# A change to a kernel

A Trainium2 kernel in Tile for eight cores. Each change is traced through the code before it is run; then its result is given, and at the end why.

## The inputs

From the reference program:

~~~python
kernel_name = 'mk_prb_d1_jaxref_r8_3ebd5c'
~~~

The reference program's inputs, by name, type and shape, before any split over the cores:

~~~text
L0_attn_hidden_states: bfloat16 [16, 512, 128]
L0_attn_Wq: bfloat16 [128, 128]
L0_attn_bq: bfloat16 [128]
L0_attn_Wk: bfloat16 [128, 128]
L0_attn_bk: bfloat16 [128]
L0_attn_Wv: bfloat16 [128, 128]
L0_attn_bv: bfloat16 [128]
L0_attn_Wo: bfloat16 [128, 128]
L0_attn_bo: bfloat16 [128]
L0_attn_rel_k: bfloat16 [41, 8]
L0_attn_rel_v: bfloat16 [41, 8]
L0_ffn_g1: bfloat16 [128]
L0_ffn_g2: bfloat16 [128]
L0_ffn_Wq: bfloat16 [128, 128]
L0_ffn_Wkc: bfloat16 [32, 128]
L0_ffn_Wvc: bfloat16 [32, 128]
L0_ffn_Wo: bfloat16 [128, 128]
L0_ffn_Wr: bfloat16 [8, 128]
L0_ffn_expert_bias: bfloat16 [8]
L0_ffn_sW1: bfloat16 [128, 128]
L0_ffn_sW2: bfloat16 [128, 128]
L0_ffn_sW3: bfloat16 [128, 128]
L0_ffn_eW1: bfloat16 [8, 128, 128]
L0_ffn_eW2: bfloat16 [8, 128, 128]
L0_ffn_eW3: bfloat16 [8, 128, 128]
~~~

## The kernel

This version passes the check below.

~~~python
import numpy as np
import ml_dtypes
import concourse.tile as tile
import concourse.bass as bass
from concourse import mybir
F32 = mybir.dt.float32
F32R = mybir.dt.float32r
BF = mybir.dt.bfloat16
AF = mybir.ActivationFunctionType
OP = mybir.AluOpType
AX = mybir.AxisListType
BIG = 1e30
def input_shard_spec():
    return {"L0_attn_hidden_states": (("core_a", "core_b", "hbm"), None, None)}
def _consts():
    c = {}
    c["ident"] = np.eye(128)
    sel = np.zeros((128, 16, 32)); mr0 = np.zeros((128, 16, 32))
    for o in range(128):
        sel[o, o // 8, o % 8] = 1
        mr0[o, o // 8, 8:24] = 1
    c["sel"] = sel.reshape(128, 512); c["mr0"] = mr0.reshape(128, 512)
    ind = np.zeros((4, 32, 512)); mq = np.zeros((4, 32, 512))
    kk = np.arange(512)
    mq[:, :8] = 1 / np.sqrt(8.0)
    for i in range(16):
        ind[:, 8 + i] = kk < 32 * i - 19
        mq[:, 8 + i] = (kk // 32 == i) / np.sqrt(8.0)
    ind[:, 24] = 1
    c["ind"] = ind.reshape(128, 512); c["mq"] = mq.reshape(128, 512)
    ohk = np.zeros((128, 70))
    for x in range(70):
        ohk[np.clip(x - 50, -20, 20) + 20, x] += 1
        ohk[40, x] -= 1
    c["ohk"] = ohk
    ohv = np.zeros((128, 512))
    for m in range(275):
        ohv[np.clip(m - 127, -20, 20) + 20, m] += 1
        ohv[40, m] -= 1
    for m in range(148):
        ohv[np.clip(m - 147, -20, 20) + 20, 275 + m] += 1
        ohv[0, 275 + m] -= 1
    c["ohv"] = ohv
    mbd = np.zeros((4, 4, 8, 32)); seli = np.zeros((4, 4, 8, 4, 32))
    for j in range(4):
        mbd[:, j, :, 3 - j::4] = 1
    for i in range(4):
        for d in range(8):
            seli[i, :, d, i, d] = 1
    c["mbd"] = mbd.reshape(128, 32); c["seli"] = seli.reshape(128, 128)
    return c
def kernel(tc, ins, outs):
    nc = tc.nc
    V, A, G, T = nc.vector, nc.scalar, nc.gpsimd, nc.tensor
    def full(t):
        return t[tuple(slice(None) for _ in t.shape)]
    A_ = lambda n: full(ins["L0_attn_" + n])
    F_ = lambda n: full(ins["L0_ffn_" + n])
    x = A_("hidden_states")
    cs = _consts()
    names = ["ident", "sel", "mr0", "ind", "ohk", "ohv", "mbd", "seli"]
    offs, w = {}, 0
    for n in names:
        offs[n] = (w, cs[n].shape[1]); w += cs[n].shape[1]
    cb_d = nc.inline_tensor(np.concatenate([cs[n] for n in names], 1).astype(ml_dtypes.bfloat16), name="cb")
    cf_d = nc.inline_tensor(np.concatenate([cs["ident"], cs["mq"]], 1).astype(np.float32), name="cf")
    from contextlib import ExitStack
    RT32 = float(np.sqrt(32.0))
    with ExitStack() as es:
        P1 = es.enter_context(tc.sbuf_pool(name="p1", bufs=1))
        PA = es.enter_context(tc.sbuf_pool(name="pa", bufs=2))
        DP = es.enter_context(tc.tile_pool(name="dp", bufs=1, space=bass.MemoryType.DRAM))
        cur, kept = {}, {}
        def once(pool, shape, dt, name, **k):
            if name not in kept:
                kept[name] = pool.tile(shape, dt, name=name, **k)
            return kept[name]
        def ring(shape, dt=F32, name="S"):
            return cur["ps"].tile(shape, dt, name=name, tag="S", bufs=cur["nS"])
        def misc(shape, dt=F32, name="M"):
            return cur["ps"].tile(shape, dt, name=name, tag="M", bufs=cur["nM"])
        def avb(shape, name):
            return cur["ps"].tile(shape, F32, name=name, tag="AV", bufs=1)
        def mm(out, lhsT, rhs, start, stop=True, **k):
            T.matmul(out, lhsT=lhsT, rhs=rhs, start=start, stop=stop, skip_group_check=True, **k)
        cur.update(ps=es.enter_context(tc.psum_pool(name="ps", bufs=1)), nS=2, nM=3)
        def natural(t, b):
            return t[:, 512 * b:512 * b + 512].rearrange("d (p t) -> d t p", t=4)
        X = P1.tile([128, 8, 128], BF, name="X")
        for b in range(2):
            (nc.scalar if b else nc.sync).dma_start(out=X[:, 4 * b:4 * b + 4, :], in_=x[b].rearrange("(p q) e -> p q e", q=4))
        CF = P1.tile([128, 640], F32, name="CF")
        CB = P1.tile([128, w], BF, name="CB")
        C = {n: CB[:, offs[n][0]:offs[n][0] + offs[n][1]] for n in names}
        ID, IDF, MQ = C["ident"], CF[:, 0:128], CF[:, 128:640]
        def load(ap, shape, name, eng=nc.sync):
            t = P1.tile(shape, BF, name=name)
            eng.dma_start(out=t[:], in_=ap)
            return t
        nc.scalar.dma_start(out=CF[:], in_=cf_d[:, :])
        nc.scalar.dma_start(out=CB[:], in_=cb_d[:, :])
        fWq = load(F_("Wq"), [128, 128], "fWq")
        fWkc = load(F_("Wkc"), [32, 128], "fWkc")
        g12 = P1.tile([128, 2], BF, name="g12")
        nc.sync.dma_start(out=g12[:, 0:1], in_=F_("g1").unsqueeze(1))
        fWvc = load(F_("Wvc"), [32, 128], "fWvc")
        fWo = load(F_("Wo"), [128, 128], "fWo")
        aWq = load(A_("Wq"), [128, 128], "aWq")
        aWk = load(A_("Wk"), [128, 128], "aWk")
        cols = P1.tile([128, 4], BF, name="cols")
        rk, rv = A_("rel_k"), A_("rel_v")
        rkt, rvt = rk.tensor, rv.tensor
        nc.sync.dma_start(out=cols[:, 2:3], in_=bass.AP(rkt, 0, [[0, 16], [1, 8], [1, 1]]))
        nc.sync.dma_start(out=cols[:, 3:4], in_=bass.AP(rkt, 320, [[0, 16], [1, 8], [1, 1]]))
        nc.sync.dma_start(out=cols[:, 0:1], in_=A_("bq").unsqueeze(1))
        nc.sync.dma_start(out=cols[:, 1:2], in_=A_("bk").unsqueeze(1))
        rk41 = load(rk, [41, 8], "rk41")
        rv41 = load(rv, [41, 8], "rv41")
        bvb = P1.tile([128, 128], BF, name="bvb")
        nc.sync.dma_start(out=bvb[:], in_=A_("bv").partition_broadcast(128))
        rvb = P1.tile([128, 2, 8], BF, name="rvb")
        nc.sync.dma_start(out=rvb[:], in_=bass.AP(rvt, 0, [[0, 128], [320, 2], [1, 8]]))
        bob = P1.tile([128, 128], BF, name="bob")
        nc.sync.dma_start(out=bob[:], in_=A_("bo").partition_broadcast(128))
        nc.sync.dma_start(out=g12[:, 1:2], in_=F_("g2").unsqueeze(1))
        fWr = load(F_("Wr"), [8, 128], "fWr")
        ebb = P1.tile([128, 8], BF, name="ebb")
        nc.sync.dma_start(out=ebb[:], in_=F_("expert_bias").partition_broadcast(128))
        WvT = P1.tile([128, 128], BF, name="WvT")
        WoT = P1.tile([128, 128], BF, name="WoT")
        for t, ap in ((WvT, A_("Wv")), (WoT, A_("Wo"))):
            nc.sync.dma_start_transpose(out=t[:].unsqueeze(1), in_=ap)
        WT = {}
        for n in ("1", "3", "2"):
            t = WT[n] = P1.tile([128, 9, 128], BF, name="WT" + n)
            nc.sync.dma_start_transpose(out=t[:, 0:8, :].rearrange("p e f -> p (e f)").unsqueeze(1), in_=F_("eW" + n).rearrange("e f d -> (e f) d"))
            nc.sync.dma_start_transpose(out=t[:, 8:9, :], in_=F_("sW" + n))
        QK = P1.tile([128, 2, 4, 512], BF, name="QK", tag="u2")
        wsrc = P1.tile([128, 512], BF, name="wsrc")
        V.memset(wsrc[:], 0.0)
        def warm(n, rhs):
            pj = ring([128, 512])
            for _ in range(n):
                mm(pj[:], wsrc[:, 0:128], rhs, True)
        warm(16, wsrc[:])
        neg = P1.tile([128, 16], F32, name="neg")
        G.memset(neg[:], -0.5)
        wup = P1.tile([128, 1], F32, name="wup")
        A.activation(out=wup[:], in_=neg[:, 0:1], func=AF.Exp)
        zf = P1.tile([128, 128], F32, name="zf")
        G.memset(zf[:], 0.0)
        G.memset(zf[:, 64:96], 1.0)
        VF = P1.tile([128, 8, 64], F32R, name="VF")
        V.tensor_copy(out=VF[:, :, 32:64], in_=zf[:, 64:96].unsqueeze(1).to_broadcast([128, 8, 32]))
        negc = P1.tile([128, 1], F32, name="negc")
        G.memset(negc[:], -35.0)
        rkrep = P1.tile([41, 4, 32], BF, name="rkrep")
        TB = P1.tile([128, 4, 70], BF, name="TB")
        rwt = [P1.tile([128, 4, 4, 101], BF, name=f"rw{i}") for i in range(2)]
        NRS = 3
        rst = [P1.tile([128, 16 * 288 + 96], BF, name=f"rs{i}") for i in range(NRS)]
        st = P1.tile([128, 8, 6], F32, name="st")
        mv = P1.tile([128, 8, 2], F32, name="mv")
        vv = P1.tile([128, 2, 2, 4], F32, name="vv")
        nmr = P1.tile([128, 8], F32, name="nmr")
        xnb = P1.tile([128, 8, 128], BF, name="xnb", tag="xnb")
        nx = P1.tile([128, 8, 128], F32, name="nx")
        g12f = P1.tile([128, 2], F32, name="g12f")
        nh = P1.tile([128, 1024], BF, name="nh")
        nl = P1.tile([128, 1024], BF, name="nl")
        U = P1.tile([128, 2048], BF, name="U", tag="ev1")
        xnT, WqTx, WkTx = U[:, 0:1024], U[:, 1024:1536], U[:, 1536:2048]
        SELQ = P1.tile([128, 512], BF, name="SELQ")
        D = P1.tile([128, 1], F32, name="D")
        WqfT = P1.tile([128, 128], BF, name="WqfT")
        WkfT = P1.tile([128, 4, 32], BF, name="WkfT")
        WvfT = P1.tile([128, 32], BF, name="WvfT")
        lastc = [None]
        def fproj(b, k, dst):
            cl = slice(512 * b, 512 * b + 512)
            wt = WkfT[:].rearrange("p a b -> p (a b)") if k else WqfT[:]
            pq = misc([128, 512])
            mm(pq[:], wt, nh[:, cl], True, False)
            mm(pq[:], wt, nl[:, cl], False)
            lastc[0] = A.copy(out=dst[:, 2 * k, :], in_=pq[:])
            V.tensor_tensor(out=dst[:, 2 * k + 1, :], in0=pq[:], in1=dst[:, 2 * k, :], op=OP.subtract)
        def fvals(b, dst):
            pv = misc([128, 4, 32])
            for t in range(4):
                cl = slice(512 * b + t * 128, 512 * b + t * 128 + 128)
                mm(pv[:, t, :], nh[:, cl], WvfT[:], t == 0, False)
                mm(pv[:, t, :], nl[:, cl], WvfT[:], False)
            V.tensor_copy(out=dst[:, :, 0:32], in_=pv[:])
        pws, ptrs = [], [misc([128, 4, 128]) for _ in range(2)]
        def stats(b):
            sl = slice(4 * b, 4 * b + 4)
            for t in range(4 * b, 4 * b + 4):
                V.bn_stats(out=st[:, t, :], in_=X[:, t, :])
            for t in range(4 * b, 4 * b + 4):
                V.bn_aggr(out=mv[:, t, :], in_=st[:, t, :])
            V.tensor_scalar(out=vv[:, b, 0, :], in0=mv[:, sl, 1], scalar1=1e-5, scalar2=None, op0=OP.add)
            V.tensor_scalar(out=vv[:, b, 1, :], in0=mv[:, sl, 1], scalar1=1.0 + 1e-6, scalar2=1e-11, op0=OP.mult, op1=OP.add)
            vf = vv[:, b].rearrange("p a b -> p (a b)")
            pws.append(G.tensor_tensor(out=vf, in0=vf, in1=neg[:, 0:8], op=OP.pow))
        def normed(b, ts):
            for t in ts:
                V.tensor_scalar(out=nx[:, 4 * b + t, :], in0=X[:, 4 * b + t, :], scalar1=mv[:, 4 * b + t, 0:1],
                                scalar2=vv[:, b, 1, t:t + 1], op0=OP.subtract, op1=OP.mult)
                T.transpose(ptrs[b][:, t, :], nx[:, 4 * b + t, :], IDF)
        def high(b):
            A.activation(out=natural(nh, b), in_=ptrs[b][:], func=AF.Identity, scale=g12f[:, 0:1])
        def low(b):
            V.scalar_tensor_tensor(out=natural(nl, b), in0=ptrs[b][:], scalar=g12f[:, 0:1], in1=natural(nh, b), op0=OP.mult, op1=OP.subtract)
        with tc.manual_schedule(engines={mybir.EngineType.DVE}):
            stats(0)
            stats(1)
            pw0 = pws[1]
            normed(0, range(4))
            V.tensor_copy(out=g12f[:, 0:1], in_=g12[:, 0:1])
            high(0)
            ptw = misc([128, 8, 128], BF)
            T.transpose(ptw[:, 1, 0:32], fWkc[:], ID[0:32, 0:32])
            T.transpose(ptw[:, 0, :], fWq[:], ID)
            T.transpose(ptw[:, 2, 0:32], fWvc[:], ID[0:32, 0:32])
            V.tensor_copy(out=WkfT[:], in_=ptw[:, 1, 0:32].unsqueeze(1).to_broadcast([128, 4, 32]))
            V.tensor_copy(out=WqfT[:], in_=ptw[:, 0, :])
            V.tensor_copy(out=WvfT[:], in_=ptw[:, 2, 0:32])
            for b in range(2):
                V.scalar_tensor_tensor(out=nmr[:, 4 * b:4 * b + 4], in0=mv[:, 4 * b:4 * b + 4, 0], scalar=-1.0, in1=vv[:, b, 0, :],
                                       op0=OP.mult, op1=OP.mult)
            normed(1, range(2))
            low(0)
            normed(1, range(2, 4))
            fproj(0, 1, QK[:, 0])
            fproj(0, 0, QK[:, 0])
            high(1)
            low(1)
            cf = P1.tile([128, 2], F32, name="cf_")
            V.tensor_copy(out=cf[:], in_=cols[:, 2:4])
            V.tensor_tensor(out=D[:], in0=cf[:, 0:1], in1=cf[:, 1:2], op=OP.subtract)
            V.scalar_tensor_tensor(out=SELQ[:], in0=C["mr0"], scalar=D[:], in1=C["sel"], op0=OP.mult, op1=OP.add)
        WofT = P1.tile([128, 128], F32, name="WofT")
        WrT = P1.tile([128, 8], BF, name="WrT")
        bqk = P1.tile([128, 8], F32, name="bqk")
        Qn = P1.tile([128, 2, 4, 512], BF, name="Qn")
        Kn = P1.tile([128, 2, 4, 512], BF, name="Kn")
        MT = P1.tile([128, 128 * 8], BF, name="MT")
        MR = P1.tile([128, 160], BF, name="MR")
        ML = P1.tile([128, 160], BF, name="ML")
        Va = P1.tile([128, 16, 17, 16], BF, name="Va")
        BV = P1.tile([128, 2, 16, 8], F32, name="BV")
        xn = nx
        RS = {}
        def late_memsets():
            with tc.issue_after(pw0.ins):
                late_memsets_()
        def late_memsets_():
            G.memset(rkrep[:], 0.0)
            G.memset(TB[:], 0.0)
            for i in range(2):
                G.memset(rwt[i][:], 0.0)
            for i in range(2):
                G.memset(cpad[i][:], 0.0)
            G.memset(rst[0][:], 0.0)
            G.memset(Va[:], 0.0)
            G.memset(Va[:, :, 0:16, 8:9], 1.0)
            for i in range(1, NRS):
                G.memset(rst[i][:], 0.0)
            for t in range(8):
                G.tensor_scalar(out=xn[:, t, :], in0=X[:, t, :], scalar1=mv[:, t, 0:1], scalar2=vv[:, t // 4, 0, t % 4:t % 4 + 1],
                                op0=OP.subtract, op1=OP.mult)
        def xnt(b):
            ptb = misc([128, 4, 128], BF)
            with tc.issue_after(lastc[0].ins):
                for t in range(4 * b, 4 * b + 4):
                    A.activation(out=xnb[:, t, :], in_=X[:, t, :], func=AF.Identity, scale=vv[:, b, 0, t % 4:t % 4 + 1], bias=nmr[:, t:t + 1])
            for t in range(4 * b, 4 * b + 4):
                T.transpose(ptb[:, t % 4, :], xnb[:, t, :], ID)
            V.tensor_copy(out=natural(xnT, b), in_=ptb[:])
        def selw():
            pwk = misc([128, 512])
            mm(pwk[:], aWk[:], C["sel"], True)
            A.copy(out=WkTx[:], in_=pwk[:])
            pwq = misc([128, 512])
            mm(pwq[:], aWq[:], SELQ[:], True)
            V.tensor_copy(out=WqTx[:], in_=pwq[:])
        def selb():
            pb = misc([128, 16])
            for hg in range(4):
                mm(pb[:, hg:hg + 1], SELQ[:, hg * 128:hg * 128 + 128], cols[:, 0:1], hg == 0)
            for hg in range(4):
                mm(pb[:, 4 + hg:5 + hg], C["sel"][:, hg * 128:hg * 128 + 128], cols[:, 1:2], False, False)
                mm(pb[:, 4 + hg:5 + hg], C["sel"][:, hg * 128:hg * 128 + 128], cols[:, 3:4], False)
            V.tensor_copy(out=bqk[:], in_=pb[:, 0:8])
        def qk(b, hg, k):
            pq = misc([128, 512])
            mm(pq[:], (WkTx if k else WqTx)[:, hg * 128:hg * 128 + 128], xnT[:, b * 512:b * 512 + 512], True)
            if k:
                V.scalar_tensor_tensor(out=Kn[:, b, hg, :], in0=pq[:], scalar=bqk[:, 4 + hg:5 + hg], in1=C["ind"], op0=OP.add, op1=OP.add)
            else:
                V.scalar_tensor_tensor(out=Qn[:, b, hg, :], in0=pq[:], scalar=bqk[:, hg:hg + 1], in1=MQ, op0=OP.add, op1=OP.mult)
        def reltabs():
            V.tensor_copy(out=rkrep[:, :, 0:8], in_=rk41[:].unsqueeze(1).to_broadcast([41, 4, 8]))
            pt_ = misc([128, 70])
            mm(pt_[:], rkrep[:].rearrange("p a b -> p (a b)"), C["ohk"][0:41, :], True)
            for g in range(4):
                V.tensor_copy(out=TB[32 * g:32 * g + 32, g, :], in_=pt_[32 * g:32 * g + 32, :])
            pf_ = misc([128, 4, 8])
            for m in range(4):
                mm(pf_[:, m, :], C["ohv"][0:41, m * 128:m * 128 + 128], rv41[:], m == 0)
            ft = P1.tile([128, 4, 8], BF, name="ft")
            V.tensor_copy(out=ft[:], in_=pf_[:])
            fd = DP.tile([512, 8], BF, name="fd")
            nc.sync.dma_start(out=fd[:].rearrange("(m p) d -> p m d", p=128), in_=ft[:])
            fdt = fd[:].tensor
            nc.sync.dma_start(out=MT[:], in_=bass.AP(fdt, 0, [[8, 128], [1, 1024]]))
            nc.sync.dma_start(out=MR[:], in_=bass.AP(fdt, 128 * 8, [[8, 128], [1, 160]]))
            nc.sync.dma_start(out=ML[:], in_=bass.AP(fdt, 275 * 8, [[8, 128], [1, 160]]))
        def wts1():
            p_ = misc([128, 4, 128], BF)
            T.transpose(p_[:, 1, :], fWo[:], ID)
            T.transpose(p_[:, 3, 0:8], fWr[:], ID[0:8, 0:8])
            V.tensor_copy(out=WofT[:], in_=p_[:, 1, :])
            V.tensor_copy(out=WrT[:], in_=p_[:, 3, 0:8])
            for v in range(2):
                V.tensor_tensor(out=BV[:, v], in0=bvb[:].rearrange("p (h d) -> p h d", d=8),
                                in1=rvb[:, v, :].unsqueeze(1).to_broadcast([128, 16, 8]), op=OP.add)
        def vals(b):
            pvv = misc([128, 4, 128])
            for t in range(4):
                mm(pvv[:, t, :], xnT[:, (4 * b + t) * 128:(4 * b + t) * 128 + 128], WvT[:], t == 0)
            for v in range(2):
                V.tensor_tensor(out=Va[:, 8 * b + v:8 * b + 8:2, 0:16, 0:8], in0=pvv[:].rearrange("p t (h d) -> p t h d", d=8),
                                in1=BV[:, v].unsqueeze(1).to_broadcast([128, 4, 16, 8]), op=OP.add)
        def near(b, hg, qt):
            u = 4 * b + hg
            rw = rwt[u % 2]
            pr_ = misc([128, 280])
            mm(pr_[:], Qn[:, b, hg, qt * 128:qt * 128 + 128], TB[:].rearrange("p a b -> p (a b)"), True)
            V.tensor_copy(out=rw[:, qt, :, 0:70], in_=pr_[:].rearrange("p (a b) -> p a b", a=4))
            if qt == 3:
                rd = once(DP, [128, 1616], BF, f"rd{u}")
                nc.sync.dma_start(out=rd[:], in_=rw[:].rearrange("p a b c -> p (a b c)"))
                rs = RS[u] = rst[u % NRS]
                rsv = rs[:, 0:16 * 288].rearrange("p (a c) -> p a c", c=288)
                for i in range(4):
                    src = bass.AP(rd[:].tensor, 32 * i * 1616 + 31, [[1615, 32], [101, 16], [1, 70]])
                    nc.sync.dma_start(out=rsv[32 * i:32 * i + 32, :, 96 + 32 * i + 13:96 + 32 * i + 83], in_=src)
        from functools import partial as F
        qcs, cms = {}, {}
        cpad = [P1.tile([128, 4, 4, 32], BF, name=f"cpad{i}") for i in range(2)]
        subs = {}
        def sub_a(u, g):
            b, hg = u // 4, u % 4
            if g == 0:
                cms[u] = PA.tile([128, 4, 4], F32, name="cm")
            s = subs[u, g] = misc([128, 4, 96])
            for qt in range(4):
                q0 = qt * 128
                lo = min(max(q0 - 32, 0), 320)
                mm(s[:, qt, :], Qn[32 * g:32 * g + 32, b, hg, q0:q0 + 128], Kn[32 * g:32 * g + 32, b, hg, lo:lo + 192:2], qt == 0, False)
        def sub_b(u, g):
            rs, s = RS[u], subs[u, g]
            for qt in range(4):
                q0 = qt * 128
                lo = min(max(q0 - 32, 0), 320)
                k0, k1 = max(q0 - 32, 0), min(q0 + 160, 512)
                base = (qt * 4 + g) * 288 + 96 + k0 - q0 + 32
                mm(s[:, qt, (k0 - lo) // 2:(k1 - lo) // 2], ID, rs[:, base:base + k1 - k0:2], False)
            V.tensor_reduce(out=cms[u][:, :, g], in_=s[:], axis=AX.X, op=OP.max)
        def neg_c(u, off):
            V.tensor_scalar(out=cpad[u % 2][:, :, :, 24], in0=cms[u][:], scalar1=-1.0, scalar2=-off, op0=OP.mult, op1=OP.add)
        def set_c(u):
            b, hg = u // 4, u % 4
            cp = cpad[u % 2]
            pc_ = misc([128, 4, 128])
            for qt in range(4):
                mm(pc_[:, qt, :], cp[:, qt].rearrange("p a b -> p (a b)"), ID, qt == 0)
            qc = qcs[u] = PA.tile([128, 512], BF, name="qc")
            V.tensor_tensor(out=qc[:], in0=pc_[:].rearrange("p a b -> p (a b)"), in1=Qn[:, b, hg, :], op=OP.add)
        NR = lambda u, q: F(near, 0, u, q)
        pre = [F(fvals, 0, VF[:, 0:4]), F(xnt, 0), selw, wts1, selb, F(fproj, 1, 1, QK[:, 1]), F(qk, 0, 0, 0), late_memsets, reltabs, F(fproj, 1, 0, QK[:, 1])]
        pre += [NR(0, 0), NR(0, 1), F(fvals, 1, VF[:, 4:8]), NR(0, 2), NR(0, 3), F(qk, 0, 0, 1), F(qk, 0, 1, 0)]
        pre += [NR(1, 0), NR(1, 1), NR(1, 2), NR(1, 3), F(qk, 0, 1, 1)]
        pre += [F(f, 0, g) for gs in ((0, 1), (2, 3)) for f in (sub_a, sub_b) for g in gs] + [F(neg_c, 0, 60.0), F(qk, 0, 2, 0), F(qk, 0, 2, 1), F(set_c, 0)]
        class Filler:
            def __init__(self, items, slots):
                self.items, self.n, self.k, self.done = items, slots, 0, 0
            def __call__(self):
                self.k += 1
                upto = min(len(self.items), -(-len(self.items) * self.k // (self.n - 2)))
                while self.done < upto:
                    self.items[self.done]()
                    self.done += 1
        OA = P1.tile([128, 8, 4, 32], F32, name="OA")
        RR = P1.tile([128, 160], F32, name="RR")
        def out_a(po):
            pe_ = PA.tile([128, 512], F32, name="pe_")
            V.tensor_copy(out=pe_[:], in_=po[:])
            return pe_
        def out_b(b, pr, pe_):
            pt3 = misc([128, 4, 128])
            for t in range(4):
                T.transpose(pt3[:, t, :], pe_[:, t:512:4], IDF)
            rl = RR[:, 128 + 16 * b + 8 * pr:136 + 16 * b + 8 * pr].rearrange("p (t h) -> p t h", t=4)
            V.reciprocal(out=rl, in_=pt3[:, :, 32:128:64])
            V.tensor_tensor(out=OA[:, 4 * b:4 * b + 4, 2 * pr:2 * pr + 2, :],
                            in0=pt3[:].rearrange("p t (h d) -> p t h d", h=2)[:, :, :, 0:32],
                            in1=rl.unsqueeze(3).to_broadcast([128, 4, 2, 32]), op=OP.mult)
        def ffn_attn(b, qk_, vf, step, crow=None, tag="pt", bufs=6):
            po = [avb([128, 512], "po"), misc([128, 512])]
            def pv(kt, ps):
                for pr in range(2):
                    for j in range(2):
                        mm(po[pr][64 * j:64 * j + 64, :], vf[:, kt, :], ps[pr][:, j, :], kt == 0, kt == 3, tile_position=(0, 64 * j))
                    if pr == 0:
                        step()
            prev = None
            for kt in range(4):
                ss_ = [ring([128, 2, 512]) for _ in range(2)]
                for i, (q_, k_) in enumerate(((0, 2), (0, 3), (1, 2))):
                    for h in range(4):
                        r = slice(32 * h, 32 * h + 32)
                        mm(ss_[h // 2][:, h % 2, :], qk_[r, k_, kt * 128:kt * 128 + 128], qk_[r, q_, :], i == 0, False)
                ps = []
                for pr in range(2):
                    if crow is not None:
                        for j in range(2):
                            r = 32 * (2 * pr + j)
                            mm(ss_[pr][:, j, :], crow[1][r:r + 1], crow[0][r:r + 1, 2 * pr + j, :], False)
                    p = PA.tile([128, 2, 512], F32R, name="pfx", tag=tag, bufs=bufs)
                    A.activation(out=p[:], in_=ss_[pr][:], func=AF.Exp, scale=1.0 / RT32, bias=negc[:] if crow is None else 0.0)
                    ps.append(p)
                step()
                if prev is not None:
                    pv(*prev)
                prev = (kt, ps)
            def end():
                pv(*prev)
                return [F(out_b, b, pr, out_a(po[pr])) for pr in range(2)]
            return end
        fill = Filler(pre, 16)
        with tc.manual_schedule(engines={mybir.EngineType.PE}):
            end = ffn_attn(0, QK[:, 0], VF[:, 0:4], fill)
            pre += end()
            end = ffn_attn(1, QK[:, 1], VF[:, 4:8], fill)
            while fill.done < len(pre):
                fill()
            ffn_last = end()
        X2 = OA[:].rearrange("p t h d -> p t (h d)")
        ss = P1.tile([128, 2, 8], F32, name="ss")
        junk = P1.tile([128, 128], F32, name="junk")
        lg = P1.tile([128, 8, 8], F32, name="lg")
        tk = P1.tile([128, 8, 8], F32, name="tk")
        CBR = {}
        OTs = {}
        def res_a(b):
            po2 = misc([128, 4, 128])
            for t in range(4):
                T.transpose(po2[:, t, :], OA[:, 4 * b + t].rearrange("p h d -> p (h d)"), IDF)
            OT = PA.tile([128, 4, 128], F32, name="OT", tag="pe_")
            A.copy(out=OT[:], in_=po2[:])
            OTs[b] = OT
        def res_b(b):
            OT = OTs[b]
            pw = misc([128, 4, 128])
            for t in range(4):
                mm(pw[:, t, :], OT[:, t, :], WofT[:], t == 0)
            V.tensor_tensor(out=X2[:, 4 * b:4 * b + 4, :], in0=pw[:], in1=xn[:, 4 * b:4 * b + 4, :], op=OP.add)
            for t in range(4 * b, 4 * b + 4):
                V.scalar_tensor_tensor(out=junk[:], in0=X2[:, t, :], scalar=1.0, in1=X2[:, t, :], op0=OP.mult, op1=OP.mult,
                                       accum_out=ss[:, 0, t:t + 1])
            sl = slice(4 * b, 4 * b + 4)
            V.tensor_scalar(out=ss[:, 1, sl], in0=ss[:, 0, sl], scalar1=1 / 128.0, scalar2=1e-6, op0=OP.mult, op1=OP.add)
            G.tensor_tensor(out=ss[:, 1, sl], in0=ss[:, 1, sl], in1=neg[:, 0:4], op=OP.pow)
            if b == 0:
                V.tensor_copy(out=g12f[:, 1:2], in_=g12[:, 1:2])
            for t in range(4 * b, 4 * b + 4):
                G.tensor_scalar(out=nx[:, t, :], in0=X2[:, t, :], scalar1=ss[:, 1, t:t + 1], scalar2=None, op0=OP.mult)
        def res2_a(b):
            cl = slice(512 * b, 512 * b + 512)
            pt2 = misc([128, 4, 128])
            for t in range(4):
                T.transpose(pt2[:, t, :], nx[:, 4 * b + t, :], IDF)
            p2 = pt2[:].rearrange("p a b -> p (a b)")
            A.activation(out=nh[:, cl], in_=p2, func=AF.Identity, scale=g12f[:, 1:2])
            V.scalar_tensor_tensor(out=nl[:, cl], in0=p2, scalar=g12f[:, 1:2], in1=nh[:, cl], op0=OP.mult, op1=OP.subtract)
        def res2_b(b):
            pl = misc([128, 4, 8])
            for t in range(4):
                tok = slice(512 * b + 128 * t, 512 * b + 128 * t + 128)
                mm(pl[:, t, :], nh[:, tok], WrT[:], t == 0, False)
                mm(pl[:, t, :], nl[:, tok], WrT[:], False)
            V.tensor_tensor(out=lg[:, 4 * b:4 * b + 4, :], in0=pl[:], in1=ebb[:].unsqueeze(1).to_broadcast([128, 4, 8]), op=OP.add)
            for t in range(4 * b, 4 * b + 4):
                V.max(out=tk[:, t, :], in_=lg[:, t, :])
        rts = {}
        def route_a():
            t1b = tk[:, :, 0:1].to_broadcast([128, 8, 8])
            t2b = tk[:, :, 1:2].to_broadcast([128, 8, 8])
            rt = once(P1, [128, 4, 8, 8], F32, "rt")
            V.tensor_tensor(out=rt[:, 0], in0=lg[:], in1=t1b, op=OP.subtract)
            A.activation(out=rt[:, 1], in_=rt[:, 0], func=AF.Exp)
            rz = once(P1, [128, 6, 8], F32, "rz")
            V.tensor_tensor(out=rz[:, 1, :].unsqueeze(2), in0=tk[:, :, 1:2], in1=tk[:, :, 0:1], op=OP.subtract)
            A.activation(out=rz[:, 1, :], in_=rz[:, 1, :], func=AF.Exp)
            V.tensor_reduce(out=rz[:, 0, :], in_=rt[:, 1], axis=AX.X, op=OP.add)
            V.reciprocal(out=rz[:, 0, :], in_=rz[:, 0, :])
            V.scalar_tensor_tensor(out=rz[:, 1, :], in0=rz[:, 1, :], scalar=-1.0, in1=rz[:, 0, :], op0=OP.add, op1=OP.mult)
            A.activation(out=rz[:, 1, :], in_=rz[:, 1, :], func=AF.Exp)
            V.tensor_scalar(out=rz[:, 2, :], in0=rz[:, 1, :], scalar1=1.0, scalar2=None, op0=OP.add)
            V.reciprocal(out=rz[:, 2, :], in_=rz[:, 2, :])
            V.tensor_tensor(out=rz[:, 3, :], in0=rz[:, 1, :], in1=rz[:, 2, :], op=OP.mult)
            V.tensor_tensor(out=rz[:, 4, :], in0=rz[:, 2, :], in1=rz[:, 3, :], op=OP.subtract)
            V.tensor_tensor(out=rt[:, 2], in0=lg[:], in1=t2b, op=OP.is_ge)
            V.tensor_tensor(out=rt[:, 2], in0=rt[:, 2], in1=rz[:, 3, :].unsqueeze(2).to_broadcast([128, 8, 8]), op=OP.mult)
            V.tensor_tensor(out=rt[:, 3], in0=lg[:], in1=t1b, op=OP.is_ge)
            V.tensor_tensor(out=rt[:, 3], in0=rt[:, 3], in1=rz[:, 4, :].unsqueeze(2).to_broadcast([128, 8, 8]), op=OP.mult)
            cmb = once(P1, [128, 64], BF, "cmb")
            V.tensor_tensor(out=cmb[:].rearrange("p (e t) -> p t e", e=8), in0=rt[:, 2], in1=rt[:, 3], op=OP.add)
            rts["cmb"] = cmb
        def route_b():
            cmb = rts["cmb"]
            pc = misc([64, 128], BF)
            T.transpose(pc[:], cmb[:], ID)
            cmT = once(P1, [64, 128], BF, "cmT")
            V.tensor_copy(out=cmT[:], in_=pc[:])
            cd = once(DP, [64, 128], BF, "cd")
            nc.sync.dma_start(out=cd[:], in_=cmT[:])
            for b in range(2):
                cbr = once(P1, [128, 8, 512], BF, f"CBR{b}", tag=f"u{b + 1}")
                nc.sync.dma_start(out=cbr[:], in_=cd[:].rearrange("(e t) q -> e (t q)", e=8)[:, b * 512:b * 512 + 512].partition_broadcast(128))
                CBR[b] = cbr
        def xbias():
            G.tensor_tensor(out=X2[:], in0=X2[:], in1=X[:], op=OP.add)
            G.tensor_tensor(out=X2[:], in0=X2[:], in1=bob[:].unsqueeze(1).to_broadcast([128, 8, 128]), op=OP.add)
        ob = P1.tile([128, 8, 128], BF, name="ob", tag="xnb")
        PD = P1.tile([128, 4, 16, 168], BF, name="PD")
        xes, ats = {}, {}
        def unit(u, plan, delay=False):
            b, hg = u // 4, u % 4
            qc, rs = qcs[u], RS[u]
            xt = avb([128, 512], "xt")
            def av(kt, pt):
                n1 = 128 * (kt + 1)
                for v, q0, q1 in ((1, 0, n1), (0, n1, 512)):
                    for g in range(4):
                        h = 4 * hg + g
                        if q1 > q0:
                            mm(xt[32 * g:32 * g + 32, q0:q1], Va[:, 2 * (4 * b + kt) + v, h:h + 2, :].rearrange("p a b -> p (a b)"),
                               pt[:, g, q0:q1], kt == 0 and v == 1, False, tile_position=(0, 32 * g))
            def hot():
                for g in range(4):
                    mm(xt[32 * g:32 * g + 32, :], wsrc[:, 0:32], wsrc[:], False, False, tile_position=(0, 32 * g))
            def keep(kt, pt):
                q0 = max(0, kt * 128 - 20)
                q1 = min(512, kt * 128 + 148)
                G.tensor_copy(out=PD[:, kt, 4 * hg:4 * hg + 4, q0 - kt * 128 + 20:q1 - kt * 128 + 20], in_=pt[:, :, q0:q1])
            prev, pts = None, []
            for kt in range(4):
                pl = plan[kt]
                pt = PA.tile([128, 4, 512], BF, name="pt", tag="pt", bufs=6)
                for f in pl.get("R", []):
                    f()
                ss_ = [ring([128, 2, 512]) for _ in range(2)]
                alt = u >= 6 or u >= 2 and kt in (1, 2)
                def base(g):
                    mm(ss_[g // 2][:, g % 2, :], Kn[32 * g:32 * g + 32, b, hg, kt * 128:kt * 128 + 128], qc[32 * g:32 * g + 32, :], True, False)
                for g in range(2 if alt else 4):
                    base(g)
                for gp in range(2):
                    s = ss_[gp]
                    if gp and alt:
                        base(2)
                        base(3)
                    for j in range(2):
                        g = 2 * gp + j
                        def rel(qt, c, q0, q1):
                            base = (qt * 4 + g) * 288 + 96 + c
                            mm(s[:, j, qt * 128 + q0:qt * 128 + q1], rs[:, base:base + 128], ID[:, q0:q1], False)
                        rel(kt, 32, 0, 128)
                        if kt < 3:
                            rel(kt + 1, -96, 0, 32)
                        if kt > 0:
                            rel(kt - 1, 160, 108, 128)
                    A.activation(out=pt[:, 2 * gp:2 * gp + 2, :], in_=s[:], func=AF.Exp)
                if not delay:
                    keep(kt, pt)
                for f in pl.get("F", []):
                    f()
                if prev is not None:
                    av(*prev)
                for f in pl.get("C", []):
                    f()
                prev = (kt, pt)
                pts.append(prev)
            if delay:
                for p in pts:
                    keep(*p)
            last = prev
            def finish():
                av(*last)
                if hg == 0:
                    xes[b] = PA.tile([128, 4, 512], BF, name="xe")
                V.tensor_copy(out=xes[b][:, hg, :], in_=xt[:])
            return finish
        def tail(b, qt):
            st_ = {}
            t_ = 4 * b + qt
            def band():
                bd = misc([128, 16, 32])
                first = [True] * 4
                sets = [(qt, 20 + 4 * (8 * i + jj), i, jj, MT, 124 - 4 * (8 * i + jj)) for jj in range(8) for i in range(4)]
                l = [(qt - 1, 148 + 4 * jj, 0, jj, ML, 124 - 4 * jj - 108) for jj in range(0, 5)] if qt > 0 else []
                r = [(qt + 1, 4 * (jj - 3), 3, jj, MR, 124 - 4 * (24 + jj)) for jj in range(3, 8)] if qt < 3 else []
                for k in range(5):
                    sets += l[k:k + 1] + r[k:k + 1]
                for kt, col, i, jj, mt, s0 in sets:
                    mm(bd[32 * i:32 * i + 32, :, 4 * jj:4 * jj + 4], mt[:, 8 * s0:8 * s0 + 32], PD[:, kt, :, col:col + 4],
                       first[i], False, tile_position=(0, 32 * i))
                    first[i] = False
                u4 = st_["u4"] = PA.tile([128, 16, 32], BF, name="u4", tag="u4", bufs=4)
                V.tensor_tensor(out=u4[:], in0=bd[:], in1=C["mbd"].unsqueeze(1).to_broadcast([128, 16, 32]), op=OP.mult)
            def comp():
                u4 = st_["u4"]
                xc = misc([128, 4, 128])
                for i in range(4):
                    for g in range(4):
                        mm(xc[32 * g:32 * g + 32, :, 32 * i:32 * i + 32], C["seli"][:, 32 * i:32 * i + 32],
                           u4[:, g:16:4, :], i == 0, False, tile_position=(0, 32 * g))
                xf = st_["xf"] = PA.tile([128, 4, 128], BF, name="xf")
                if b:
                    mm(xc[:], ID, xes[b][:, :, qt * 128:qt * 128 + 128], False)
                    A.copy(out=xf[:], in_=xc[:])
                else:
                    V.tensor_tensor(out=xf[:], in0=xc[:], in1=xes[b][:, :, qt * 128:qt * 128 + 128], op=OP.add)
            def norm():
                xf = st_["xf"]
                pn = misc([128, 16, 32], BF)
                for hg in range(4):
                    T.transpose(pn[:, 4 * hg:4 * hg + 4, :].rearrange("p a b -> p (a b)"), xf[:, hg, :], ID)
                ra = RR[:, 16 * t_:16 * t_ + 16]
                V.reciprocal(out=ra, in_=pn[:, :, 8])
                an = st_["an"] = PA.tile([128, 16, 8], BF, name="an")
                V.tensor_tensor(out=an[:], in0=pn[:, :, 0:8], in1=ra.unsqueeze(2).to_broadcast([128, 16, 8]), op=OP.mult)
            def back():
                pa_ = misc([128, 128], BF)
                T.transpose(pa_[:], st_["an"][:].rearrange("p a b -> p (a b)"), ID)
                if qt == 0:
                    ats[b] = PA.tile([128, 512], BF, name="aT")
                (A.copy if b else V.tensor_copy)(out=ats[b][:, 128 * qt:128 * qt + 128], in_=pa_[:])
            def wo():
                pw_ = misc([128, 128])
                mm(pw_[:], ats[b][:, qt:512:4], WoT[:], True)
                V.tensor_tensor(out=X2[:, t_, :], in0=pw_[:], in1=X2[:, t_, :], op=OP.add)
            return [band, comp, norm, back, wo]
        def mix(*lists):
            keyed = [((i + 0.5) / len(l), k, f) for k, l in enumerate(lists) for i, f in enumerate(l)]
            return [f for _, _, f in sorted(keyed, key=lambda t: (t[0], t[1]))]
        def gather(lo, hi, pool, tag):
            n = (hi - lo) * 128
            every = pool.tile([128, 8, n], BF, name="every", tag=tag)
            with tc.collective(replica_groups=[list(range(8))], shared_outs=[every[:]], sems=1) as cc:
                (recv,) = cc.sems
                cc.remote_dma_broadcast_einops(every[:], ob[:, lo:hi, :].rearrange("p t e -> p (t e)"), remote_sem=recv,
                                               repeat="R p f -> S p R f")
                cc.wait_inc(recv, 16, acquire=[every[:]])
            b, q = lo // 4, lo % 4
            dst = full(outs[0]).rearrange("(r b) (p q) e -> b p r (q e)", b=2, q=4)[b][:, :, q * 128:q * 128 + n]
            for k, eng in ((0, nc.sync), (1, nc.scalar if hi == 8 else nc.sync)):
                eng.dma_start(out=dst[:, 4 * k:4 * k + 4, :], in_=every[:, 4 * k:4 * k + 4, :])
        t0 = [tail(0, qt) for qt in range(4)]
        extra = {0: {0: ffn_last + [F(vals, 0)], 1: [F(res_a, 0)], 2: [F(res_b, 0)], 3: [F(xnt, 1)]},
                 1: {0: [F(res_a, 1)], 1: [F(res_b, 1), xbias], 2: [F(vals, 1)], 3: [F(res2_a, 0)]},
                 2: {1: [F(res2_b, 0)], 2: [F(res2_a, 1)], 3: [F(res2_b, 1), route_a]},
                 4: {0: [route_b]},
                 5: {0: [t0[0][1]], 2: [t0[1][1], t0[0][2]], 3: [t0[0][3]]},
                 6: {0: [t0[2][1], t0[1][2]], 1: [t0[1][3]], 2: [t0[3][1], t0[2][2]], 3: [t0[2][3]]},
                 7: {0: [t0[3][2]], 1: [t0[3][3]], 2: [t0[0][4], t0[1][4]], 3: [t0[2][4], t0[3][4]]}}
        fin = None
        with tc.manual_schedule(engines={mybir.EngineType.PE}):
            for u in range(8):
                plan = [{"R": [], "F": [], "C": []} for _ in range(4)]
                if fin is not None:
                    plan[0]["C"].append(fin)
                if u == 4:
                    for k in range(4):
                        plan[k]["C"].append(t0[k][0])
                if u < 6:
                    plan[0]["F"] += [F(near, (u + 2) // 4, (u + 2) % 4, qt) for qt in range(4)]
                if u < 7:
                    for k, gs in ((1, (0, 1)), (2, (2, 3))):
                        plan[k]["R"] += [F(sub_a, u + 1, g) for g in gs]
                        plan[k]["F"] += [F(sub_b, u + 1, g) for g in gs]
                    plan[2]["F"] += [F(neg_c, u + 1, 60.0)]
                    plan[3]["F"] += [F(set_c, u + 1)]
                for k, fs in extra.get(u, {}).items():
                    plan[k]["F"] += fs
                if u < 5:
                    plan[3]["F"] += [F(qk, (u + 3) // 4, (u + 3) % 4, 0), F(qk, (u + 3) // 4, (u + 3) % 4, 1)]
                fin = unit(u, plan, u == 4)
            fin()
        def moe(pieces, items, deep=False):
            groups = ((8,), (0, 1), (2, 3), (4, 5), (6, 7))
            units = [(p, es) for p in pieces for es in groups]
            fill = Filler(items, len(units) + 1)
            pms, pend = {}, []
            def down(p, es, h):
                b, t0_ = p
                if es == groups[0]:
                    pms[p] = avb([128, 2, 128], "pm") if t0_ == 0 else misc([128, 2, 128])
                pm = pms[p]
                for j, e in enumerate(es):
                    for t in range(2):
                        mm(pm[:, t, :], h[:, j, t * 128:t * 128 + 128], WT["2"][:, e, :], e == 8 and t == 0, e == 7)
                if es == groups[-1]:
                    V.tensor_tensor(out=ob[:, 4 * b + t0_:4 * b + t0_ + 2, :], in0=pm[:], in1=X2[:, 4 * b + t0_:4 * b + t0_ + 2, :], op=OP.add)
            for k, (p, es) in enumerate(units):
                b, t0_ = p
                n = len(es)
                tok = slice(b * 512 + t0_ * 128, b * 512 + t0_ * 128 + 256)
                if deep and k % 3 == 2:
                    a_, b_ = misc([128, 2, 256]), misc([128, 2, 256])
                    a_, b_ = a_[:, 0:n], b_[:, 0:n]
                else:
                    ab = ring([128, 2, 2, 256])
                    a_, b_ = ab[:, 0, 0:n], ab[:, 1, 0:n]
                for j, e in enumerate(es):
                    mm(a_[:, j, :], WT["1"][:, e, :], nh[:, tok], j == 0)
                for j, e in enumerate(es):
                    mm(b_[:, j, :], WT["3"][:, e, :], nh[:, tok], j == 0)
                hm = PA.tile([128, 4, 2, 256], BF, name="hm", tag="pt", bufs=6)
                sa, h = hm[:, 0, 0:n], hm[:, 1, 0:n]
                A.activation(out=sa, in_=a_, func=AF.Silu)
                if n == 2 and (not deep or es in ((0, 1), (4, 5))):
                    A.copy(out=hm[:, 3], in_=b_)
                    b_ = hm[:, 3]
                V.tensor_tensor(out=h, in0=b_, in1=sa, op=OP.mult)
                if n == 2:
                    h2 = hm[:, 2]
                    (G if not deep and es == (0, 1) else V).tensor_tensor(
                        out=h2, in0=h, in1=CBR[b][:, es[0]:es[0] + 2, t0_ * 128:t0_ * 128 + 256], op=OP.mult)
                    h = h2
                pend.append((p, es, h))
                fill()
                if len(pend) > 2 + deep:
                    down(*pend.pop(0))
            for x in pend:
                down(*x)
        def exact_ffn(b):
            QX = PA.tile([128, 4, 512], BF, name="QX", tag="pt", bufs=6)
            VX = PA.tile([128, 16, 64], F32R, name="VX", tag="pt", bufs=6)
            CR = PA.tile([128, 4, 512], BF, name="CR", tag="pt", bufs=6)
            one = PA.tile([128, 128], BF, name="one")
            V.memset(one[:], 1.0)
            V.tensor_copy(out=VX[:, 0:4, 32:64], in_=zf[:, 64:96].unsqueeze(1).to_broadcast([128, 4, 32]))
            fproj(b, 1, QX)
            fproj(b, 0, QX)
            fvals(b, VX[:, 0:4])
            for h in range(4):
                r = slice(32 * h, 32 * h + 32)
                pc_ = misc([128, 4, 128])
                for t in range(4):
                    s = misc([128, 512])
                    for i, (q_, k_) in enumerate(((0, 2), (0, 3), (1, 2))):
                        mm(s[:], QX[r, q_, 128 * t:128 * t + 128], QX[r, k_, :], i == 0, False)
                    mx = PA.tile([128, 1], F32, name="mx")
                    V.tensor_reduce(out=mx[:], in_=s[:], axis=AX.X, op=OP.max)
                    mb = PA.tile([128, 128], BF, name="mb")
                    V.tensor_scalar(out=mb[:], in0=mx[:].to_broadcast([128, 128]), scalar1=-1.0, scalar2=None, op0=OP.mult)
                    mm(pc_[:, t, :], mb[:], ID, t == 0)
                V.tensor_copy(out=CR[r, h, :], in_=pc_[r].rearrange("p a b -> p (a b)"))
            end = ffn_attn(b, QX, VX[:, 0:4], lambda: None, (CR[:], one[:]), "xe", 2)
            for f in end():
                f()
        def exact_c(u):
            b, hg = u // 4, u % 4
            for qt in range(4):
                near(b, hg, qt)
            rs = RS[u]
            cms[u] = PA.tile([128, 4, 4], F32, name="cm")
            for qt in range(4):
                for g in range(4):
                    s = misc([128, 512])
                    q0 = qt * 128
                    k0, k1 = max(q0 - 32, 0), min(q0 + 160, 512)
                    base = (qt * 4 + g) * 288 + 96 + k0 - q0 + 32
                    mm(s[:], Qn[32 * g:32 * g + 32, b, hg, q0:q0 + 128], Kn[32 * g:32 * g + 32, b, hg, :], True, False)
                    mm(s[:, k0:k1], ID, rs[:, base:base + k1 - k0], False)
                    V.tensor_reduce(out=cms[u][:, qt, g:g + 1], in_=s[:], axis=AX.X, op=OP.max)
            neg_c(u, 0.0)
            set_c(u)
        def exact():
            for b in range(2):
                cl = slice(512 * b, 512 * b + 512)
                ptr = misc([128, 4, 128])
                for t in range(4):
                    V.tensor_scalar(out=nx[:, 4 * b + t, :], in0=X[:, 4 * b + t, :], scalar1=mv[:, 4 * b + t, 0:1],
                                    scalar2=vv[:, b, 1, t:t + 1], op0=OP.subtract, op1=OP.mult)
                    T.transpose(ptr[:, t, :], nx[:, 4 * b + t, :], IDF)
                A.activation(out=natural(nh, b), in_=ptr[:], func=AF.Identity, scale=g12f[:, 0:1])
                V.scalar_tensor_tensor(out=natural(nl, b), in0=ptr[:], scalar=g12f[:, 0:1], in1=natural(nh, b), op0=OP.mult, op1=OP.subtract)
            for b in range(2):
                exact_ffn(b)
            for t in range(8):
                V.tensor_scalar(out=xn[:, t, :], in0=X[:, t, :], scalar1=mv[:, t, 0:1], scalar2=vv[:, t // 4, 0, t % 4:t % 4 + 1],
                                op0=OP.subtract, op1=OP.mult)
            for b in range(2):
                res_a(b)
                res_b(b)
            xbias()
            for b in range(2):
                res2_a(b)
                res2_b(b)
            route_a()
            route_b()
            for u in range(8):
                exact_c(u)
                unit(u, [{}] * 4)()
                if u % 4 == 3:
                    for fs in zip(*[tail(u // 4, qt) for qt in range(4)]):
                        for f in fs:
                            f()
            moe([(0, 0), (0, 2)], [])
        def unsafe():
            ok = P1.tile([128, 160], F32, name="ok")
            cnt = P1.tile([128, 1], F32, name="cnt")
            V.tensor_scalar(out=ok[:], in0=RR[:], scalar1=1e-35, scalar2=None, op0=OP.is_gt)
            V.scalar_tensor_tensor(out=ok[:], in0=RR[:], scalar=1e28, in1=ok[:], op0=OP.is_lt, op1=OP.mult, accum_out=cnt[:])
            pk = misc([1, 1])
            mm(pk[:], cnt[:], zf[:, 64:65], True)
            flag = P1.tile([1, 1], mybir.dt.int32, name="flag")
            V.tensor_scalar(out=flag[:], in0=pk[:], scalar1=-1.0, scalar2=160.0 * 128, op0=OP.mult, op1=OP.add)
            return nc.values_load(flag[0:1, 0:1], min_val=0, max_val=160 * 128)
        tails = [tail(1, qt) for qt in range(4)]
        with tc.manual_schedule(engines={mybir.EngineType.PE}):
            moe([(0, 0), (0, 2)], mix(tails[0], tails[1], tails[2], tails[3]))
        with tc.If(unsafe() > 0, preferred_fallthrough_block=False) as arms:
            exact()
            moe([(1, 0), (1, 2)], [])
        with arms.Else():
            with tc.manual_schedule(engines={mybir.EngineType.PE}):
                moe([(1, 0), (1, 2)], [], True)
        for k in range(4):
            gather(2 * k, 2 * k + 2, P1, f"ev{k % 2}")
~~~

## The check

Each version is built for the chip and then run in the instruction-level simulator with its race detector on. The run must end, and the outputs must be finite and agree with the reference within bounds. A version can fail by a data race, a semaphore race, a deadlock, NaN or inf, wrong values, a read of memory that it has not written, or a refusal by the build. The simulator fills memory that was never written with NaN and refuses most reads of bytes that still belong to an earlier tile. Tile gives a tile its slot at its first write; tiles of one tag take their slots in the order in which the code first writes them, while other ready work may be reordered; a deadlock over slots is found when the kernel is built.

## Change 1, to the kernel above

~~~diff
--- before.py
+++ after.py
@@ -641,7 +641,7 @@
                     T.transpose(pn[:, 4 * hg:4 * hg + 4, :].rearrange("p a b -> p (a b)"), xf[:, hg, :], ID)
                 ra = RR[:, 16 * t_:16 * t_ + 16]
                 V.reciprocal(out=ra, in_=pn[:, :, 8])
-                an = st_["an"] = PA.tile([128, 16, 8], BF, name="an")
+                an = st_["an"] = PA.tile([128, 16, 8], BF, name="an", bufs=6)
                 V.tensor_tensor(out=an[:], in0=pn[:, :, 0:8], in1=ra.unsqueeze(2).to_broadcast([128, 16, 8]), op=OP.mult)
             def back():
                 pa_ = misc([128, 128], BF)
@@ -822,6 +822,7 @@
                         for f in fs:
                             f()
             moe([(0, 0), (0, 2)], [])
+        flags = []
         def unsafe():
             ok = P1.tile([128, 160], F32, name="ok")
             cnt = P1.tile([128, 1], F32, name="cnt")
@@ -831,15 +832,15 @@
             mm(pk[:], cnt[:], zf[:, 64:65], True)
             flag = P1.tile([1, 1], mybir.dt.int32, name="flag")
             V.tensor_scalar(out=flag[:], in0=pk[:], scalar1=-1.0, scalar2=160.0 * 128, op0=OP.mult, op1=OP.add)
-            return nc.values_load(flag[0:1, 0:1], min_val=0, max_val=160 * 128)
+            flags.append(flag)
         tails = [tail(1, qt) for qt in range(4)]
         with tc.manual_schedule(engines={mybir.EngineType.PE}):
-            moe([(0, 0), (0, 2)], mix(tails[0], tails[1], tails[2], tails[3]))
-        with tc.If(unsafe() > 0, preferred_fallthrough_block=False) as arms:
+            moe([(0, 0), (0, 2)], mix(*[t[:3] for t in tails]) + [unsafe])
+        with tc.If(nc.values_load(flags[0][0:1, 0:1], min_val=0, max_val=160 * 128) > 0, preferred_fallthrough_block=False) as arms:
             exact()
             moe([(1, 0), (1, 2)], [])
         with arms.Else():
             with tc.manual_schedule(engines={mybir.EngineType.PE}):
-                moe([(1, 0), (1, 2)], [], True)
+                moe([(1, 0), (1, 2)], [t[3] for t in tails] + [t[4] for t in tails], True)
         for k in range(4):
             gather(2 * k, 2 * k + 2, P1, f"ev{k % 2}")
~~~

### Trace

1. Hunks, in order.
 - `an` gets `bufs=6` in place of the pool's 2 (256 B a slot, 1 KiB more per partition).
 - `flags = []` is added.
 - `unsafe()` appends `flag` and no longer returns the loaded value.
 - The first `moe` is given `t[:3]` of each tail (band, comp, norm), then `unsafe`.
 - The `If` reads `flags[0]`.
 - The Else `moe` is given the four `back`, then the four `wo`. Tags touched: `an`, `aT`, `M`.

2. Space. P1 comes to about 156.6 KB (PD 21504, rst 28224, Qn and Kn 16384, u1 and u2 16384, and the rest). PA comes to about 49.9 KB, `pt` 24576 among it. The sum is near 206,400 of about 212,800 bytes, so about 6.4 KB stays free.

3. Do all filler items run? First `moe`: 10 units, `n` = 11, `upto = ceil(13k/9)`: 2, 3, 5, 6, 8, 9, 11, 12, 13. All 13 are out at the ninth of ten calls, so `flags[0]` exists before the `If`. Else: `ceil(8k/9)` gives 1, 2, 3, 4, 5, 6, 7, 8, so all are out at call 8.

4. Does `unsafe` read RR before it is complete? Columns 0:64 come from the first four tails, 64:128 from `V.reciprocal(out=ra...)` in `norm` of `tails`, and 128:160 from `out_b`. `mix` of three-item lists orders bands, comps, norms; `unsafe` is item 12, after norms 8 to 11. Each read follows its writer in the code, and Tile adds the waits. `zf[:, 64:65]` was set to 1.0 early.

5. Could PE's fixed order deadlock over M (3 slots) in the first `moe`? Units k=4 and 5: comp2 and comp3, then norm0. `xf` has 2 slots, so the copy to xf2 waits for norm0's transposes of xf0. xc2 and xc3 hold two M slots and pn0 takes the third. The misc `pm` of piece (0,2) first appears in `down` of unit 5 at k=7, after norm3. Thus pn0 is written, xf0 is freed, xf2 written and xc2 released. At k=8 `pk` needs a slot beside `pm`; one comes free as pn tiles are evacuated. No cycle there.

6. `an` slots across the branch. Four `an` tiles are written before the `If` and read only in Else, so they may stay held through the If arm. `exact` calls four norms before four backs, with 6-4=2 slots. Can that stall? an0 and an1 are written; pn2 and pn3 wait in two M slots for `an`; pa_0 comes next in tag M and gets the third slot. `back` 0 reads an0, which frees its slot for an2. This arm has no manual PE order, so the ready transpose may go. Two slots suffice, the same number this arm had before.

7. Else, M by unit. k=0: back0. k=1: back1. k=2: a_, b_, back2. k=3: back3. k=4: wo0. k=5: a_, b_, wo1. k=6: wo2. k=7: wo3. k=8: a_, b_, then `pm` of (1,2). Each pa_ is evacuated by `A.copy`, each pw_ by the add into X2, each a_/b_ by Silu and the multiply; none of these needs a later PE instruction in order to finish, apart from `hm`. `hm` has 6 slots of tag `pt`, and at most four units are pending, so this stays clear. First pm of (1,0) is on AV.

8. Names in Else. `exact()` is traced first and sets `ats[1]` to a tile of its own arm. Could Else read that tile? `back` with `qt == 0` comes first in the list and assigns `ats[1]` anew; `st_["an"]` is per closure and belongs to `tails`. All four backs precede wo0, whose `qt:512:4` slice needs columns from every back.

9. Is X2 updated before `ob` reads it? For (1,0), `down` of unit 4 runs when pending exceeds 3, at k=7, after that trip's `fill()`, call 8. `wo` 0 to 3 are all out by then, so both the (1,0) and (1,2) adds follow them.

10. If arm: skipped backs and wos of `tails` are not missed, since `exact` rewrites X2 in `res_b`, builds its own tails for both b, and then runs both `moe` groups.

11. Nothing found breaks. The riskiest new access is the Else read of `st_["an"]` written before the branch; `bufs=6` keeps its four slots apart from the two that `exact` needs, and call 8 of the filler closes the X2 order. Forecast: it passes.

Verdict before the run: it passes the check (chance of passing: 87 in 100).

### Result

The version passed the check.

## Why change 1 passed

A near version deadlocked:

~~~text
concourse.bass_interp.DeadlockException: Deadlock detected!
Tile an_2895 (needed by I-2896, InstTensorTensor from kernel.py::645) is waiting for a slot of tag 'an' (without tag= or offset=, a tile's tag is its name) of pool 'pa' (bufs=2); all of that tag's slots are held by an_2865, an_2887.
Tile M_2937 (needed by I-2938, InstMatmult from kernel.py::85) is waiting for a slot of tag 'M' (without tag= or offset=, a tile's tag is its name) of pool 'ps' (bufs=3); all of that tag's slots are held by M_2889, M_2912, M_2920.
If the tiles on a line above must be live at the same time, raise bufs= for their tag or give some of them another tag.
[cut]
~~~

From that version to this one:

~~~diff
--- before.py
+++ after.py
@@ -642,5 +642,5 @@
                 ra = RR[:, 16 * t_:16 * t_ + 16]
                 V.reciprocal(out=ra, in_=pn[:, :, 8])
-                an = st_["an"] = PA.tile([128, 16, 8], BF, name="an")
+                an = st_["an"] = PA.tile([128, 16, 8], BF, name="an", bufs=6)
                 V.tensor_tensor(out=an[:], in0=pn[:, :, 0:8], in1=ra.unsqueeze(2).to_broadcast([128, 16, 8]), op=OP.mult)
             def back():
~~~

The riskiest place is the lifetime of `an`. `mix(*[t[:3] for t in tails]) + [unsafe]` runs four `norm`s in the first `moe`, while every `back` of `tails`, the only reader of its `st_["an"]`, now sits in the Else list. So four `an` tiles are live at once when that `moe` ends. The rule comes from the message: tiles of one tag that must be live together need as many slots. `bufs=6` gives those four a slot each and leaves two for the `norm`s in `exact()`.

The near version differs only in lacking `bufs=6`. Its message shows `an_2895` waiting while `an_2865` and `an_2887` hold both slots. Likely these are the first two `norm`s' tiles, whose readers come only after the branch. The third `norm` then could not drain its PSUM tile, so the three M slots filled and `M_2937` waited behind `M_2889`, `M_2912`, `M_2920`; likely two undrained `pn` tiles and the `pm` of piece (0, 2), with `pk` of `unsafe` waiting. In the original kernel `back` followed `norm` in the same `moe`, so two slots sufficed.

Later reads hold too: RR is complete before `unsafe`, item 13 of 13, and the last `wo` is issued by call 8, before the first `ob` add of the Else `moe`.

On a chip. No chip run of this version is shown, and a pass in the simulator leaves that open.

The trace in hindsight. Step 6 decided it: four `an` tiles live across the branch, two slots left for `exact()`. Step 10 is false in "and then runs both `moe` groups": `exact()` ends with `moe([(0, 0), (0, 2)], [])`, and the group (1, 0), (1, 2) is called after it in the If arm; the conclusion stands. Step 7 is false for `b_` at k=8: that unit's group is (4, 5), so `A.copy` into `hm[:, 3]` evacuates `b_` and the multiply reads the copy; this needs no later PE instruction either, so its conclusion stands too. The filler counts recount correctly: 13 items out by call 9, 8 items by call 8. The pass settles that the space fits and that the build finds no slot cycle, for M in steps 5 and 7 as well as for `an`. What two slots do in the first `moe` is shown only by the near version. Whether the check's inputs entered the If arm is not printed.

To carry over. When a consumer is moved past a branch while its producer stays before it, count the tiles of that tag that are then live together, add what the other arm needs, and compare with `bufs`.
